# Two-layer graph attention with layer norm, MLP and residual add

A Trainium2 kernel in Tile, and a series of changes to it. Each change is traced through the code, then its result is given.

A first loop runs over 49 tiles of 128 nodes: the Vector engine takes the moments, TensorE spreads each mean over the partitions, and the centred, rectified features are multiplied by `w1` and stored in `table[1]`. `layer_edges` then runs once per layer over 196 groups of four 128-edge tiles: GpSimd gathers source rows ten groups ahead into `G`, `meet` and `join` fetch each edge's destination factor through `mask`, and `pair` sums the weighted rows by destination in `o_ps`. `gather_up` keeps a running sum whose 128 partitions stand for a window of 128 nodes that moves by 32 per group, and hands finished node tiles to `node.steps`, which writes `table[2]` in layer 1 and the output in layer 2. Pools with a fixed number of slots per tag hold the tiles, and Tile derives all semaphores from the accesses. `hold` tests whether the scores and the edge order suit this path, and `tc.If(pre2.is_bad)` runs `general` when they do not.

## The inputs

The reference program's inputs, by name, type and shape:

~~~text
x: float32 [6250, 768]
src: int32 [100000]
dst: int32 [100000]
L0_gnn_W1: float32 [768, 256]
L0_gnn_a_src1: float32 [4, 64]
L0_gnn_a_dst1: float32 [4, 64]
L0_gnn_b1: float32 [256]
L0_gnn_W2: float32 [256, 256]
L0_gnn_a_src2: float32 [1, 256]
L0_gnn_a_dst2: float32 [1, 256]
L0_gnn_b2: float32 [256]
L0_gnn_Wm1: float32 [256, 256]
L0_gnn_bm1: float32 [256]
L0_gnn_Wm2: float32 [256, 768]
L0_gnn_bm2: float32 [768]
~~~

## The kernel

This version passes the check below.

~~~python
from contextlib import ExitStack
from types import SimpleNamespace
import concourse.bass as bass
import concourse.tile as tile
from concourse import mybir
from concourse.bass import ds
from concourse.masks import make_identity
from concourse._compat import with_exitstack
F32 = mybir.dt.float32
BF16 = mybir.dt.bfloat16
I32 = mybir.dt.int32
AF = mybir.ActivationFunctionType
ALU = mybir.AluOpType
AX = mybir.AxisListType
P = 128
N = 6250
E = 100000
IN_DIM = 768
HID = 256
OUT_DIM = 768
SLOPE = 0.2
EPS = 1e-5
BIG = 1e30
NT = -(-N // P)
NQ = 4 * NT
TPG = 4
NG = NQ
LEAD = 2 * P
EP = NG * TPG * P
NET = NG * TPG
FIRST = LEAD // P
LAST = -(-(LEAD + E) // P)
NU = NG // 2
AHEAD = 10
PAD_DST = 1 << 20
LIMIT = 20.0
TPC = 8
CH = P * TPC
NCH = EP // CH
@with_exitstack
def kernel_body(
    ctx: ExitStack,
    tc: tile.TileContext,
    x: bass.AP,
    xT: bass.AP,
    src_cols: bass.AP,
    dst_cols: bass.AP,
    dst_rows: bass.AP,
    W1: bass.AP,
    W1T: bass.AP,
    A1: bass.AP,
    b1: bass.AP,
    W2: bass.AP,
    W2T: bass.AP,
    A2: bass.AP,
    b2: bass.AP,
    Wm1: bass.AP,
    bm1: bass.AP,
    Wm2: bass.AP,
    bm2: bass.AP,
    out: bass.AP,
):
    nc = tc.nc
    KI = IN_DIM // P
    KH = HID // P
    def pool(name, bufs, **kw):
        return ctx.enter_context(tc.tile_pool(name=name, bufs=bufs, **kw))
    const = pool("const", 1)
    dram = pool("dram", 1, space=bass.MemoryType.DRAM)
    edges_stack = ExitStack()
    ps = edges_stack.enter_context(tc.tile_pool(name="ps", bufs=2, space=bass.MemoryType.PSUM))
    def bcast(src, n, off=0):
        return bass.AP(tensor=src.tensor, offset=src.offset + off, ap=[[0, P], [1, n]])
    ident = const.tile([P, P], F32, name="ident")
    make_identity(nc, ident)
    iota = const.tile([P, P], F32, name="iota")
    nc.gpsimd.iota(iota, pattern=[[1, P]], base=0, channel_multiplier=0,
                   allow_small_or_imprecise_dtypes=True)
    pidx = const.tile([P, 1], F32, name="pidx")
    nc.gpsimd.iota(pidx, pattern=[[0, 1]], base=0, channel_multiplier=1,
                   allow_small_or_imprecise_dtypes=True)
    wbase = const.tile([P, NG, TPG], F32, name="wbase")
    nc.gpsimd.iota(wbase, pattern=[[32, NG], [0, TPG]], base=-64, channel_multiplier=0,
                   allow_small_or_imprecise_dtypes=True)
    iota_ps = ps.tile([P, P], F32, name="iota_ps", bufs=1)
    nc.vector.tensor_copy(iota_ps, iota)
    eps_c = const.tile([P, 1], F32, name="eps_c")
    nc.vector.memset(eps_c, EPS)
    ones_c = const.tile([P, 1], F32, name="ones_c")
    nc.vector.memset(ones_c, 1.0)
    keep = const.tile([P, 4], F32, name="keep")
    nc.vector.memset(keep, 1.0)
    for k in range(4):
        nc.vector.memset(keep[32 * k:32 * k + 32, k:k + 1], 0.0)
    src_i = const.tile([P, NET], I32, name="src_i")
    dst_f = const.tile([P, NET], F32, name="dst_f")
    dcol = const.tile([P, NET], F32, name="dcol")
    dmod_d = dram.tile([NCH, CH], BF16, name="dmod_d")
    flags = const.tile([P, 4], F32, name="flags")
    heads = {1: 4, 2: 1}
    RW = {1: 4 * (HID // 4 + 1), 2: HID + 2}
    TW = {1: RW[1] + 4, 2: RW[2]}
    table, sd = {}, {}
    for layer, H in heads.items():
        table[layer] = dram.tile([NT * P, TW[layer]], F32, name=f"table{layer}")
        sd[layer] = const.tile([P, NT, 2 * H], F32, name=f"sd{layer}")
    def with_scores(ps, wp, W, WT, A, K, H, name):
        loaded = weights_in(wp, WT, A, K, H, name)
        w = wp.tile([P, K, HID + 2 * H], F32, name=name)
        nc.sync.dma_start(w[:, :, :HID], W.rearrange("(k p) f -> p k f", p=P))
        scores_in(ps, w, *loaded, K, H)
        return w
    def weights_in(wp, WT, A, K, H, name):
        a = wp.tile([P, KH, 2 * H], F32, name=f"{name}a")
        nc.scalar.dma_start(a, A.rearrange("(j p) h -> p j h", p=P))
        wt = wp.tile([P, KH, K * P], F32, name=f"{name}T")
        nc.sync.dma_start(wt, WT.rearrange("(j p) f -> p j f", p=P))
        return wt, a
    def scores_in(ps, w, wt, a, K, H):
        p = ps.tile([P, K, 2 * H], F32, name="aps", tag="e")
        for k in range(K):
            for j in range(KH):
                nc.tensor.matmul(p[:, k], wt[:, j, k * P:(k + 1) * P], a[:, j],
                                 start=(j == 0), stop=(j == KH - 1))
        nc.vector.tensor_copy(w[:, :, HID:], p)
    def runs(n):
        return [(a, b) for a, b in ((0, n // 16 * 16), (n // 16 * 16, n)) if a < b]
    def load_x(xp, i):
        n = min(P, N - i * P)
        t = xp.tile([P, IN_DIM], F32, name="xt", tag="xt")
        if n < P:
            nc.vector.memset(t, 0.0)
        for a, b in runs(n):
            nc.sync.dma_start(t[a:b], x[i * P + a:i * P + b])
        return t, n
    def heads_row(row):
        return row[:, :RW[1]].rearrange("p (h c) -> p h c", h=4)
    def edge_places(ones):
        dst_i = ones.tile([P, NET], I32, name="dst_i")
        dri = ones.tile([NCH, CH], I32, name="dri")
        for to, of in ((dst_i, dst_cols), (dri, dst_rows), (src_i, src_cols)):
            nc.sync.dma_start(to, of)
            yield
            yield
        for layer in bT:
            with nc.allow_non_contiguous_dma(reason="256 numbers"):
                nc.sync.dma_start(bT[layer], {1: b1, 2: b2}[layer].rearrange("(k p) -> p k", p=P))
            yield
        drm = ones.tile([NCH, CH], BF16, name="drm")
        for d, n, w, to, f in ((dst_i, P, NET, dcol, dst_f), (dri, NCH, CH, drm, None)):
            m = ones.tile([n, w], I32, name=f"m{n}")
            nc.vector.tensor_scalar(m, d, P - 1, None, ALU.bitwise_and)
            yield
            if f is None:
                f = ones.tile([n, w], F32, name=f"f{n}")
            nc.vector.tensor_copy(f, d)
            yield
            far = ones.tile([n, w], F32, name=f"far{n}")
            nc.vector.tensor_scalar(far, f, float(N), 256.0, ALU.is_ge, ALU.mult)
            yield
            nc.vector.tensor_add(to, far, m)
            yield
        nc.sync.dma_start(dmod_d, drm)
    bT = {layer: const.tile([P, KH], F32, name=f"bT{layer}") for layer in (1, 2)}
    gp = edges_stack.enter_context(tc.tile_pool(name="gathered", bufs=AHEAD + 2))
    rowsp = edges_stack.enter_context(tc.tile_pool(name="rows", bufs=3))
    maskp = edges_stack.enter_context(tc.tile_pool(name="masks", bufs=5))
    mask_d = dram.tile([NU * P, 8 * P], BF16, name="mask_d")
    edges_stack.enter_context(tc.manual_schedule())
    with tc.tile_pool(name="w1p", bufs=1) as wp, tc.tile_pool(name="x1", bufs=6) as xp, \
            tc.tile_pool(name="wk1", bufs=3) as wk, tc.tile_pool(name="once", bufs=1) as ones:
        xs, xTs, means, cents, rs = {}, {}, {}, {}, {}
        def fetch_x(i):
            xs[i], _ = load_x(xp, i)
        def fetch_xT(i):
            xTs[i] = xp.tile([P, KI, P], F32, name="xTt")
            nc.sync.dma_start(xTs[i], xT[i].rearrange("p (k n) -> p k n", k=KI))
        def moments(i):
            xt = xs.pop(i)
            stats = wk.tile([P, 2, nc.vector.BN_STATS_DIM], F32, name="stats")
            for j in range(2):
                nc.vector.bn_stats(stats[:, j], xt[:, j * 384:(j + 1) * 384])
            mv = wk.tile([P, 2], F32, name="mv")
            nc.vector.bn_aggr(mv, stats)
            std = wk.tile([P, 1], F32, name="std")
            nc.scalar.activation(std, mv[:, 1:2], AF.Sqrt, bias=eps_c)
            rstd = wk.tile([P, 1], F32, name="rstd", bufs=4)
            means[i] = mv, std, rstd
        def spread_means(i):
            mv, _, rstd = means[i]
            m_ps = ps.tile([P, P], F32, name="mean_ps", tag="n")
            nc.tensor.matmul(m_ps, mv[:, 0:1].to_broadcast([P, P]), ident, start=True, stop=True)
            means[i] = m_ps, rstd
        def centre(i):
            m_ps, rstd = means.pop(i)
            c = wk.tile([P, KI, P], F32, name="cent")
            nc.vector.tensor_sub(c, xTs.pop(i), m_ps.unsqueeze(1).to_broadcast([P, KI, P]))
            r = wk.tile([P, KI, P], F32, name="r")
            nc.scalar.activation(r, c, AF.Relu)
            rs[i] = r, rstd
        def features1(i):
            r, rstd = rs.pop(i)
            h_ps = ps.tile([P, HID + 8], F32, name="h_ps", tag="o", bufs=3)
            for k in range(KI):
                nc.tensor.matmul(h_ps, r[:, k], w1[:, k], start=(k == 0), stop=(k == KI - 1))
            return h_ps, rstd
        def keep1(i, h_ps, rstd):
            row = wk.tile([P, TW[1]], F32, name="row")
            nc.gpsimd.memset(heads_row(row)[:, :, HID // 4:], 1.0)
            nc.scalar.activation(heads_row(row)[:, :, :HID // 4],
                                 h_ps[:, :HID].rearrange("p (h c) -> p h c", h=4), AF.Copy,
                                 scale=rstd)
            nc.scalar.activation(sd[1][:, i], h_ps[:, HID:], AF.Copy, scale=rstd)
            nc.gpsimd.tensor_copy(row[:, RW[1]:], sd[1][:, i, :4])
            nc.sync.dma_start(table[1][i * P:(i + 1) * P], row)
        fetch_x(0)
        loaded = weights_in(wp, W1T, A1, KI, 4, "w1")
        fetch_xT(0)
        w1 = wp.tile([P, KI, HID + 8], F32, name="w1")
        nc.sync.dma_start(w1[:, :, :HID], W1.rearrange("(k p) f -> p k f", p=P))
        for i in range(1, 5):
            fetch_x(i)
            fetch_xT(i)
        pieces = edge_places(ones)
        for i in range(-3, NT):
            if i == 0:
                scores_in(ps, w1, *loaded, KI, 4)
            if 0 <= i:
                if i + 5 < NT:
                    fetch_x(i + 5)
                    fetch_xT(i + 5)
                h = features1(i)
            if i + 3 < NT:
                moments(i + 3)
            if 0 <= i + 2 < NT:
                _, std, rstd = means[i + 2]
                nc.vector.reciprocal(rstd, std)
                spread_means(i + 2)
            if 0 <= i + 1 < NT:
                centre(i + 1)
            if 0 <= i:
                keep1(i, *h)
                if i >= 1:
                    next(pieces, None)
    def prepare(wk, layer, H):
        s, d = sd[layer][:, :, :H], sd[layer][:, :, H:]
        rho = wk.tile([P, NT, H], F32, name="rho")
        nc.scalar.activation(rho, d, AF.Exp, scale=SLOPE - 1.0)
        parts = wk.tile([P, NT, H, 3], BF16, name="parts")
        nc.vector.tensor_copy(parts[:, :, :, 0], rho)
        r1 = wk.tile([P, NT, H], F32, name="r1")
        nc.vector.tensor_sub(r1, rho, parts[:, :, :, 0])
        nc.vector.tensor_copy(parts[:, :, :, 1], r1)
        r2 = wk.tile([P, NT, H], F32, name="r2")
        nc.vector.tensor_sub(r2, r1, parts[:, :, :, 1])
        nc.vector.tensor_copy(parts[:, :, :, 2], r2)
        win = wk.tile([P, NG + 4, 3 * H], BF16, name="win")
        pv = parts.rearrange("p n h k -> p n (h k)").unsqueeze(2)
        for q in range(4):
            r = slice(32 * q, 32 * q + 32)
            to = win[r, q:q + NG].rearrange("p (n j) k -> p n j k", j=4)
            of = pv[r].to_broadcast([32, NT, 4, 3 * H])
            if q % 2:
                nc.scalar.activation(to, of, AF.Copy)
            else:
                nc.vector.tensor_copy(to, of)
        nc.vector.memset(win[64:96, 0:2], 0.0)
        nc.vector.memset(win[96:128, 0:3], 0.0)
        nc.vector.memset(win[0:32, NG:NG + 4], 0.0)
        e1 = wk.tile([P, NT, H], F32, name="e1")
        nc.scalar.activation(e1, s, AF.Exp)
        e2 = wk.tile([P, NT, H], F32, name="e2")
        nc.scalar.activation(e2, s, AF.Exp, scale=SLOPE)
        v = wk.tile([P, NT, H], F32, name="v")
        nc.vector.tensor_mul(v, e2, rho)
        own = wk.tile([P, NT, H], F32, name="own")
        nc.vector.tensor_max(own, v, e1)
        nc.vector.tensor_reduce(flags[:, layer - 1:layer], sd[layer].rearrange("p n k -> p (n k)"),
                                AX.X, ALU.max, apply_absolute_value=True)
        return SimpleNamespace(win=win, own=own)
    drow, mask = {}, {}
    def fetch_rows(r):
        if r < NET // 16:
            drow[r] = rowsp.tile([P, 16 * P], BF16, name="drow")
            nc.sync.dma_start(drow[r], bcast(dmod_d, 16 * P, r * 16 * P))
    def fetch_mask(u):
        if u < NU:
            mask[u] = maskp.tile([P, 8 * P], BF16, name="mask")
            nc.sync.dma_start(mask[u], mask_d[u * P:(u + 1) * P])
    def layer_edges(layer, H, node, pre, matched):
        C = HID // H
        with tc.tile_pool(name=f"eg{layer}", bufs=2) as eg, \
                tc.tile_pool(name=f"hw{layer}", bufs=4) as hwp, \
                tc.tile_pool(name=f"sum{layer}", bufs=4) as sums, \
                tc.tile_pool(name=f"sm{layer}", bufs=4) as sm:
            G, hot, e_ps, o_ps = {}, {}, {}, {}
            def tiles(g):
                return range(max(TPG * g, FIRST) - TPG * g, min(TPG * g + TPG, LAST) - TPG * g)
            def gather(g):
                if not 0 <= g < NG:
                    return
                G[g] = gp.tile([P, TPG, max(TW.values())], F32, name="G")[:, :, :TW[layer]]
                for t in tiles(g):
                    k = TPG * g + t
                    nc.gpsimd.indirect_dma_start(
                        out=G[g][:, t], out_offset=None, in_=table[layer],
                        in_offset=bass.IndirectOffsetOnAxis(ap=src_i[:, k:k + 1], axis=0))
            def both(u):
                return tiles(2 * u)[0], TPG + tiles(2 * u + 1)[-1] + 1
            def make_mask(u):
                if not 0 <= u < NU:
                    return
                if layer == 2:
                    return fetch_mask(u + 1)
                a, b = (t * P for t in both(u))
                mask[u] = maskp.tile([P, 8 * P], BF16, name="mask")
                if u == 0:
                    nc.vector.memset(mask[u][:, :a], 0.0)
                at = u % 2 * 8 * P
                nc.vector.tensor_scalar(mask[u][:, a:b], drow[u // 2][:, at + a:at + b], pidx, None,
                                        ALU.is_equal)
                nc.sync.dma_start(mask_d[u * P:(u + 1) * P], mask[u])
            def make_hot(g):
                if layer == 2 or not 0 <= g < NG:
                    return
                T = tiles(g)
                k, n = TPG * g + T[0], len(T)
                hot[g] = eg.tile([P, TPG, P], F32, name="hot", bufs=3)
                nc.vector.tensor_tensor(
                    hot[g][:, T[0]:T[0] + n], iota_ps.unsqueeze(1).to_broadcast([P, n, P]),
                    dcol[:, k:k + n].unsqueeze(2).to_broadcast([P, n, P]), ALU.is_equal)
            def meet(u):
                if not 0 <= u < NU:
                    return
                e_ps[u] = ps.tile([P, 8, 6 * H], F32, name="e_ps", tag="e")
                m = mask.pop(u)
                for t in range(*both(u)):
                    nc.tensor.matmul(e_ps[u][:, t, :3 * H], m[:, t * P:(t + 1) * P],
                                     pre.win[:, 2 * u + t // TPG + 1], start=True, stop=True)
            def join(u):
                if not 0 <= u < NU:
                    return
                T = slice(*both(u))
                nc.vector.tensor_reduce(
                    e_ps[u][:, T, 3 * H:4 * H],
                    e_ps[u][:, T, :3 * H].rearrange("p t (h k) -> p t h k", k=3), AX.X, ALU.add)
            def pair(g, p):
                if 2 * p not in tiles(g):
                    return
                T = slice(2 * p, 2 * p + 2)
                sc = G[g][:, T, RW[1]:] if layer == 1 else G[g][:, T, HID:HID + 1]
                e1 = sm.tile([P, 2, H], F32, name="e1")
                nc.scalar.activation(e1, sc, AF.Exp)
                e2 = sm.tile([P, 2, H], F32, name="e2")
                nc.scalar.activation(e2, sc, AF.Exp, scale=SLOPE)
                at = TPG * (g % 2) + 2 * p
                rho, v, w = (e_ps[g // 2][:, at:at + 2, k * H:(k + 1) * H] for k in range(3, 6))
                nc.vector.tensor_mul(v, e2, rho)
                if layer == 2:
                    w = sm.tile([P, 2, H], F32, name="w")
                    nc.vector.tensor_max(w, v, e1)
                    hw = hwp.tile([P, 2, P], F32, name="hw")
                    for t in range(2):
                        k = TPG * g + 2 * p + t
                        nc.vector.tensor_scalar(hw[:, t], iota_ps, dcol[:, k:k + 1], w[:, t],
                                                ALU.is_equal, ALU.mult)
                else:
                    nc.vector.tensor_max(w, v, e1)
                    hw = hwp.tile([P, 2, H, C + 1], F32, name="hw")
                    nc.vector.tensor_mul(
                        hw, G[g][:, T, :RW[1]].rearrange("p t (h c) -> p t h c", h=H),
                        w.unsqueeze(3).to_broadcast([P, 2, H, C + 1]))
                if g not in o_ps:
                    o_ps[g] = ps.tile([P, RW[layer]], F32, name="o_ps", tag="o", bufs=3)
                for t in range(2):
                    k = 2 * p + t
                    if layer == 2:
                        l, r = hw[:, t], G[g][:, k]
                    else:
                        l, r = hot[g][:, k], hw[:, t].rearrange("p h c -> p (h c)")
                    nc.tensor.matmul(o_ps[g], l, r[:, :RW[layer]], start=(k == tiles(g)[0]),
                                     stop=(k == TPG - 1))
            done, run, late = {}, {}, []
            def gather_up(g):
                if not 0 <= g < NG:
                    return
                acc = sums.tile([P, RW[layer]], F32, name="acc")
                last = g == NG - 1
                if g == 0:
                    nc.vector.tensor_copy(acc, o_ps.pop(g))
                else:
                    k = (g + 1) % 4
                    nc.vector.scalar_tensor_tensor(acc, run[0], ones_c if last else keep[:, k:k + 1],
                                                   o_ps.pop(g), ALU.mult, ALU.add)
                run[0] = acc
                t, q = divmod(g - 2, 4)
                if last:
                    late.append(node.steps(t, acc))
                elif 0 <= t < NT - 1:
                    if q == 0:
                        done[t] = sums.tile([P, RW[layer]], F32, name="sum", bufs=3)
                    r = slice(32 * q, 32 * q + 32)
                    nc.scalar.activation(done[t][r], acc[r], AF.Copy)
                    if q == 3:
                        late.append(node.steps(t, done.pop(t)))
            def advance():
                for step in list(late):
                    if next(step, 0) == 0:
                        late.remove(step)
            if layer == 1:
                for r in range(3):
                    fetch_rows(r)
                for u in range(2):
                    make_mask(u)
            make_hot(0)
            for g in range(AHEAD):
                gather(g)
            matched()
            meet(0)
            join(0)
            for g in range(NG):
                u, odd = divmod(g, 2)
                gather(g + AHEAD)
                pair(g, 0)
                advance()
                make_hot(g + 1)
                if odd:
                    join(u + 1)
                else:
                    if g % 4 == 0:
                        if layer == 1:
                            fetch_rows(g // 4 + 3)
                        node.prefetch(g // 4)
                    else:
                        node.ahead(g // 4)
                    meet(u + 1)
                    make_mask(u + 2)
                pair(g, 1)
                advance()
                gather_up(g - 1)
                G.pop(g)
                hot.pop(g, None)
                if layer == 1 and g == NG - 3:
                    for k in range(3):
                        fetch_mask(k)
            gather_up(NG - 1)
            while late:
                advance()
    def turn(o):
        p = ps.tile([P, KH, P], F32, name="tp", tag="n")
        for j in range(KH):
            nc.tensor.transpose(p[:, j], o[:, j * P:(j + 1) * P], ident)
        return p
    def straighten(wk, layer, p):
        rT = wk.tile([P, KH, P], F32, name="rT")
        for j in range(KH):
            nc.scalar.activation(rT[:, j], p[:, j], AF.Relu, bias=bT[layer][:, j:j + 1])
        return rT
    with tc.tile_pool(name="w2p", bufs=1) as wp, tc.tile_pool(name="wk2", bufs=2) as wk:
        w2 = []
        class Node1:
            rows, mine = {}, {}
            def prefetch(self, t):
                self.rows[t] = wk.tile([P, RW[1]], F32, name="row1", bufs=3)
                nc.sync.dma_start(self.rows[t], table[1][t * P:(t + 1) * P, :RW[1]])
            def ahead(self, t):
                C = HID // 4
                self.mine[t] = wk.tile([P, 4, C + 1], F32, name="mine")
                nc.vector.tensor_mul(self.mine[t], heads_row(self.rows.pop(t)),
                                     pre1.own[:, t].unsqueeze(2).to_broadcast([P, 4, C + 1]))
            def steps(self, t, sum_):
                C = HID // 4
                all_ = wk.tile([P, 4, C + 1], F32, name="all_")
                nc.vector.tensor_add(all_, self.mine.pop(t), sum_.rearrange("p (h c) -> p h c", h=4))
                rden = wk.tile([P, 4], F32, name="rden")
                nc.vector.reciprocal(rden, all_[:, :, C])
                o = wk.tile([P, HID], F32, name="o")
                nc.vector.tensor_mul(o.rearrange("p (h c) -> p h c", h=4), all_[:, :, :C],
                                     rden.unsqueeze(2).to_broadcast([P, 4, C]))
                p = turn(o)
                yield 1
                rT = straighten(wk, 1, p)
                h_ps = ps.tile([P, HID + 2], F32, name="h_ps", tag="n")
                for k in range(KH):
                    nc.tensor.matmul(h_ps, rT[:, k], w2[0][:, k], start=(k == 0), stop=(k == KH - 1))
                yield 1
                row = wk.tile([P, TW[2]], F32, name="row2")
                nc.scalar.activation(row[:, :HID + 1], h_ps[:, :HID + 1], AF.Copy)
                nc.vector.memset(row[:, HID + 1:], 1.0)
                nc.sync.dma_start(table[2][t * P:(t + 1) * P], row)
                nc.scalar.activation(sd[2][:, t], h_ps[:, HID:], AF.Copy)
        with tc.tile_pool(name="pre1", bufs=1) as pre:
            pre1 = prepare(pre, 1, 4)
            layer_edges(1, 4, Node1(), pre1,
                        lambda: w2.append(with_scores(ps, wp, W2, W2T, A2, KH, 1, "w2")))
    with tc.tile_pool(name="wmp", bufs=1) as wp, tc.tile_pool(name="x3", bufs=3) as xp, \
            tc.tile_pool(name="wk3", bufs=2) as wk, tc.tile_pool(name="pre2", bufs=1) as pre:
        wm1 = wp.tile([P, KH, HID], F32, name="wm1")
        wm2 = wp.tile([P, KH, OUT_DIM], F32, name="wm2")
        bm1c = wp.tile([P, KH], F32, name="bm1c")
        bm2r = wp.tile([1, OUT_DIM], F32, name="bm2r")
        ones_r = wp.tile([1, P], F32, name="ones_r")
        half = OUT_DIM // 2
        pre2 = SimpleNamespace()
        bad_i = const.tile([1, 1], I32, name="bad_i")
        def matched():
            vars(pre2).update(vars(prepare(pre, 2, 1)))
            nc.scalar.dma_start(wm1, Wm1.rearrange("(k p) f -> p k f", p=P))
            nc.scalar.dma_start(wm2, Wm2.rearrange("(k p) f -> p k f", p=P))
            with nc.allow_non_contiguous_dma(reason="256 numbers"):
                nc.scalar.dma_start(bm1c, bm1.rearrange("(k p) -> p k", p=P))
            nc.scalar.dma_start(bm2r, bass.AP(tensor=bm2.tensor, offset=bm2.offset,
                                              ap=[[0, 1], [1, OUT_DIM]]))
            nc.vector.memset(ones_r, 1.0)
        def hold(ok):
            bad = ok.tile([P, 4], F32, name="bad")
            rel = ok.tile([P, NET], F32, name="rel")
            nc.vector.tensor_sub(rel, dst_f, wbase.rearrange("p g t -> p (g t)"))
            nc.vector.tensor_reduce(flags[:, 2:3], rel, AX.X, ALU.min)
            far = ok.tile([P, NET], F32, name="far")
            nc.vector.tensor_scalar(far, dst_f, float(N), -float(PAD_DST), ALU.is_ge, ALU.mult)
            rel2 = ok.tile([P, NET], F32, name="rel2")
            nc.vector.tensor_add(rel2, rel, far)
            nc.vector.tensor_reduce(flags[:, 3:4], rel2, AX.X, ALU.max)
            nc.vector.tensor_scalar(bad[:, 0:2], flags[:, 0:2], LIMIT, None, ALU.is_gt)
            nc.vector.tensor_scalar(bad[:, 2:3], flags[:, 2:3], 0.0, None, ALU.is_lt)
            nc.vector.tensor_scalar(bad[:, 3:4], flags[:, 3:4], float(P), None, ALU.is_ge)
            n_ps = ps.tile([1, 4], F32, name="n_ps", tag="n")
            nc.tensor.matmul(n_ps, ones_c, bad, start=True, stop=True)
            n_sb = ok.tile([1, 1], F32, name="n_sb")
            nc.vector.tensor_reduce(n_sb, n_ps, AX.X, ALU.add)
            nc.vector.tensor_scalar(bad_i, n_sb, 1.0, None, ALU.min)
        class Node2:
            rows, xs = {}, {}
            def prefetch(self, t):
                self.rows[t] = wk.tile([P, RW[2]], F32, name="row3", bufs=3)
                nc.sync.dma_start(self.rows[t], table[2][t * P:(t + 1) * P])
                n = min(P, N - t * P)
                self.xs[t] = xp.tile([P, IN_DIM], F32, name="xt", tag="xt"), n
                for a, b in runs(n):
                    nc.sync.dma_start(self.xs[t][0][a:b], x[t * P + a:t * P + b])
                if t == 3:
                    with tc.tile_pool(name="ok", bufs=1) as ok:
                        hold(ok)
                if t == 6:
                    pre2.is_bad = nc.values_load(bad_i, min_val=0, max_val=1)
            def ahead(self, t):
                pass
            def steps(self, t, sum_):
                xt, n = self.xs.pop(t)
                all_ = wk.tile([P, RW[2]], F32, name="all_")
                nc.vector.scalar_tensor_tensor(all_, self.rows.pop(t), pre2.own[:, t], sum_,
                                               ALU.mult, ALU.add)
                rden = wk.tile([P, 1], F32, name="rden")
                nc.vector.reciprocal(rden, all_[:, HID + 1:])
                yield 1
                o = wk.tile([P, HID], F32, name="o")
                nc.scalar.activation(o, all_[:, :HID], AF.Copy, scale=rden)
                p = turn(o)
                yield 1
                rT = straighten(wk, 2, p)
                m_ps = ps.tile([P, KH, P], F32, name="m_ps", tag="n")
                for j in range(KH):
                    for k in range(KH):
                        nc.tensor.matmul(m_ps[:, j], wm1[:, k, j * P:(j + 1) * P], rT[:, k],
                                         start=(k == 0), stop=(k == KH - 1))
                yield 1
                mT = wk.tile([P, KH, P], F32, name="mT")
                for j in range(KH):
                    nc.scalar.activation(mT[:, j], m_ps[:, j], AF.Relu, bias=bm1c[:, j:j + 1])
                y = wk.tile([P, 2, half], F32, name="y")
                y_ps = [None, None]
                for s in range(2):
                    y_ps[s] = ps.tile([P, half], F32, name="y_ps", tag="n")
                    nc.tensor.matmul(y_ps[s], ones_r, bm2r[:, s * half:(s + 1) * half],
                                     start=True, stop=False)
                    for j in range(KH):
                        nc.tensor.matmul(y_ps[s], mT[:, j], wm2[:, j, s * half:(s + 1) * half],
                                         start=False, stop=(j == KH - 1))
                    yield 1
                for s in range(2):
                    nc.vector.tensor_add(y[:n, s], y_ps[s][:n], xt[:n, s * half:(s + 1) * half])
                    if t == NT - 1:
                        for a, b in runs(n):
                            nc.sync.dma_start(out[t * P + a:t * P + b, s * half:(s + 1) * half],
                                              y[a:b, s])
                if t < NT - 1:
                    nc.sync.dma_start(out[t * P:t * P + n], y[:n].rearrange("p s f -> p (s f)"))
        layer_edges(2, 1, Node2(), pre2, matched)
    edges_stack.close()
    with tc.If(pre2.is_bad):
        general(ctx, tc, locals())
def general(ctx, tc, v):
    nc = tc.nc
    KH = HID // P
    const, dram, bcast, ident, sd, table = (
        v[k] for k in ("const", "dram", "bcast", "ident", "sd", "table"))
    NTP = NT + 1
    RWG = 4 * (HID // 4 + 1)
    with ExitStack() as own:
        def pool(name, bufs, **kw):
            return own.enter_context(tc.tile_pool(name=name, bufs=bufs, **kw))
        keepp = pool("gen", 1)
        sm = pool("gsm", 1)
        wk = pool("gwk", 1)
        ps = pool("gps", 2, space=bass.MemoryType.PSUM)
        gdram = pool("gdram", 1, space=bass.MemoryType.DRAM)
        pidx = keepp.tile([P, 2], F32, name="gpidx")
        nc.gpsimd.iota(pidx, pattern=[[P, 2]], base=0, channel_multiplier=1,
                       allow_small_or_imprecise_dtypes=True)
        iota2 = keepp.tile([P, 2 * P], F32, name="giota2")
        nc.gpsimd.iota(iota2, pattern=[[1, 2 * P]], base=0, channel_multiplier=0,
                       allow_small_or_imprecise_dtypes=True)
        first = keepp.tile([P, NTP], F32, name="gfirst")
        nc.gpsimd.iota(first, pattern=[[P, NTP]], base=0, channel_multiplier=0,
                       allow_small_or_imprecise_dtypes=True)
        dstf_d = gdram.tile([NCH, CH], F32, name="dstf_d")
        ends = keepp.tile([P, 2], F32, name="ends")
        with tc.tile_pool(name="gonce", bufs=1) as ones:
            dri = ones.tile([NCH, CH], I32, name="gdri")
            nc.sync.dma_start(dri, v["dst_rows"])
            drf = ones.tile([NCH, CH], F32, name="gdrf")
            nc.vector.tensor_copy(drf, dri)
            nc.sync.dma_start(dstf_d, drf)
            nc.vector.tensor_reduce(ends[:NCH, 0:1], drf, AX.X, ALU.min)
            far = ones.tile([NCH, CH], F32, name="gfar")
            nc.vector.tensor_scalar(far, drf, float(N), -float(PAD_DST), ALU.is_ge, ALU.mult)
            real = ones.tile([NCH, CH], F32, name="greal")
            nc.vector.tensor_add(real, drf, far)
            nc.vector.tensor_reduce(ends[:NCH, 1:2], real, AX.X, ALU.max)
        ends_i = keepp.tile([P, 2], I32, name="ends_i")
        nc.vector.tensor_copy(ends_i[:NCH], ends[:NCH])
        ends_t = keepp.tile([P, 2], I32, name="ends_t")
        nc.vector.tensor_scalar(ends_t[:NCH], ends_i[:NCH], 7, None, ALU.arith_shift_right)
        lohi_d = gdram.tile([NCH, 2], I32, name="lohi_d")
        nc.sync.dma_start(lohi_d, ends_t[:NCH])
        lohi = keepp.tile([1, NCH, 2], I32, name="lohi")
        nc.sync.dma_start(lohi, bass.AP(tensor=lohi_d.tensor, offset=lohi_d.offset,
                                        ap=[[0, 1], [2, NCH], [1, 2]]))
        acc = keepp.tile([P, NTP, RWG], F32, name="gacc")
        nc.gpsimd.memset(acc[:, NT], 0.0)
        st = keepp.tile([P, NTP, 2, 4], F32, name="gst")
        nc.gpsimd.memset(st[:, NT], 0.0)
        def keep_nodes(layer, H, i):
            C = HID // H
            if layer == 1:
                nc.sync.dma_start(acc[:, i], table[1][i * P:(i + 1) * P, :RWG])
            else:
                nc.sync.dma_start(acc[:, i, :HID], table[2][i * P:(i + 1) * P, :HID])
                nc.vector.memset(acc[:, i, HID:HID + 1], 1.0)
            nc.vector.tensor_copy(st[:, i, :, :H], sd[layer][:, i].rearrange("p (k h) -> p k h", k=2))
        def chunk(layer, H, c, b):
            C = HID // H
            idx = sm.tile([P, TPC], I32, name="idx")
            nc.sync.dma_start(idx, v["src_cols"][:, ds(c * TPC, TPC)])
            di = sm.tile([P, TPC], I32, name="di")
            nc.sync.dma_start(di, v["dst_cols"][:, ds(c * TPC, TPC)])
            df = sm.tile([P, TPC], F32, name="df")
            nc.vector.tensor_copy(df, di)
            TWl = v["TW"][layer]
            G = wk.tile([P, TPC, TWl], F32, name="G", tag="G")
            for t in range(TPC):
                nc.gpsimd.indirect_dma_start(
                    out=G[:, t], out_offset=None, in_=table[layer],
                    in_offset=bass.IndirectOffsetOnAxis(ap=idx[:, t:t + 1], axis=0))
            sc = G[:, :, RWG:] if layer == 1 else G[:, :, HID:HID + 1]
            s_in = sm.tile([P, H, TPC], F32, name="s_in")
            nc.scalar.activation(s_in, sc.rearrange("p t h -> p h t"), AF.Copy)
            s_ps = ps.tile([P, P], F32, name="s_ps", tag="tp")
            nc.tensor.transpose(s_ps[:H * TPC], s_in.rearrange("p h t -> p (h t)"), ident)
            s_sb = sm.tile([H * TPC, P], F32, name="s_sb")
            nc.scalar.activation(s_sb, s_ps[:H * TPC], AF.Copy)
            s_d = gdram.tile([H * TPC, P], F32, name="s_d", tag=f"s_d{layer}")
            nc.sync.dma_start(s_d, s_sb)
            drow = wk.tile([P, CH], F32, name="drow", tag="drow")
            nc.scalar.dma_start(drow, bcast(dstf_d[ds(c, 1)], CH))
            base = sm.tile([P, 1], F32, name="base")
            nc.vector.tensor_copy(base, first[:, ds(b, 1)])
            nid = sm.tile([P, 2], F32, name="nid")
            nc.vector.tensor_scalar(nid, pidx, base, None, ALU.add)
            drel = sm.tile([P, TPC], F32, name="drel")
            nc.vector.tensor_scalar(drel, df, base, None, ALU.subtract)
            mask = wk.tile([P, 2, CH], F32, name="mask", tag="mask")
            pen = wk.tile([P, 2, CH], BF16, name="pen", tag="pen")
            for w in range(2):
                nc.vector.tensor_scalar(mask[:, w], drow, nid[:, w:w + 1], None, ALU.is_equal)
                nc.vector.tensor_scalar(pen[:, w], drow, nid[:, w:w + 1], -BIG, ALU.not_equal, ALU.mult)
            hot = wk.tile([P, TPC, 2 * P], F32, name="hot", tag="hot")
            for t in range(TPC):
                nc.vector.tensor_scalar(hot[:, t], iota2, drel[:, t:t + 1], None, ALU.is_equal)
            top = sm.tile([P, 2, H], F32, name="top")
            junk = wk.tile([P, CH], F32, name="junk", tag="junk")
            for h in range(H):
                S = wk.tile([P, CH], F32, name="S", tag="S")
                nc.sync.dma_start(S, bcast(s_d, CH, h * CH))
                for w in range(2):
                    nc.vector.tensor_tensor_reduce(
                        out=junk, in0=pen[:, w], in1=S, scale=1.0, scalar=-BIG,
                        op0=ALU.add, op1=ALU.max, accum_out=top[:, w, h:h + 1])
            was = sm.tile([P, 2, 2, H], F32, name="was")
            nc.vector.tensor_copy(was, st[:, ds(b, 2), :, :H])
            new = sm.tile([P, 2, H], F32, name="new")
            nc.vector.tensor_max(new, was[:, :, 0], top)
            both = sm.tile([P, 2, 2, H], F32, name="both")
            nc.vector.tensor_add(both[:, :, 0], was[:, :, 0], was[:, :, 1])
            nc.vector.tensor_add(both[:, :, 1], new, was[:, :, 1])
            m = sm.tile([P, 2, 3, H], F32, name="m")
            bf = both.rearrange("p w k h -> p w (k h)")
            nc.vector.scalar_tensor_tensor(m[:, :, 0:2].rearrange("p w k h -> p w (k h)"),
                                           bf, SLOPE, bf, ALU.mult, ALU.max)
            nc.vector.tensor_copy(m[:, :, 2], was[:, :, 1])
            nc.vector.tensor_copy(st[:, ds(b, 2), 0, :H], new)
            fall = sm.tile([P, 2, H], F32, name="fall")
            nc.vector.tensor_sub(fall, m[:, :, 0], m[:, :, 1])
            fade = sm.tile([P, 2, H], F32, name="fade")
            nc.scalar.activation(fade, fall, AF.Exp)
            e_ps = ps.tile([P, TPC, 2, H], F32, name="e_ps", tag="mm")
            for t in range(TPC):
                for w in range(2):
                    nc.tensor.matmul(e_ps[:, t], mask[:, w, t * P:(t + 1) * P], m[:, w, 1:3],
                                     start=(w == 0), stop=(w == 1))
            z = sm.tile([P, TPC, H], F32, name="z")
            nc.vector.tensor_add(z, sc, e_ps[:, :, 1])
            l = sm.tile([P, TPC, H], F32, name="l")
            nc.vector.scalar_tensor_tensor(l, z, SLOPE, z, ALU.mult, ALU.max)
            d = sm.tile([P, TPC, H], F32, name="d")
            nc.vector.tensor_sub(d, l, e_ps[:, :, 0])
            dn = sm.tile([P, TPC, H], F32, name="dn")
            nc.vector.tensor_scalar(dn, d, 0.0, None, ALU.min)
            wt = sm.tile([P, TPC, H], F32, name="wt")
            nc.scalar.activation(wt, dn, AF.Exp)
            hw = wk.tile([P, TPC, H, C + 1], F32, name="hw", tag="hw")
            gv = (G[:, :, :RWG].rearrange("p t (h c) -> p t h c", h=H)[:, :, :, :C] if layer == 1
                  else G[:, :, :HID].unsqueeze(2))
            nc.vector.tensor_mul(hw[:, :, :, :C], gv,
                                 wt.unsqueeze(3).to_broadcast([P, TPC, H, C]))
            nc.scalar.activation(hw[:, :, :, C], wt, AF.Copy)
            n = H * (C + 1)
            kept = wk.tile([P, 2, RWG], F32, name="kept", tag="kept")
            nc.vector.tensor_mul(
                kept[:, :, :n].rearrange("p w (h c) -> p w h c", h=H),
                acc[:, ds(b, 2), :n].rearrange("p w (h c) -> p w h c", h=H),
                fade.unsqueeze(3).to_broadcast([P, 2, H, C + 1]))
            for w in range(2):
                o_ps = ps.tile([P, RWG], F32, name="o_ps", tag="o")
                for t in range(TPC):
                    nc.tensor.matmul(o_ps[:, :n], hot[:, t, w * P:(w + 1) * P],
                                     hw[:, t].rearrange("p h c -> p (h c)"),
                                     start=(t == 0), stop=(t == TPC - 1))
                nc.vector.tensor_add(kept[:, w, :n], kept[:, w, :n], o_ps[:, :n])
            nc.vector.tensor_copy(acc[:, ds(b, 2), :n], kept[:, :, :n])
        def edges(layer, H):
            with tc.For_i(0, NCH) as c:
                lo = nc.values_load(lohi[:, ds(c, 1), 0], min_val=0, max_val=NT - 1)
                hi = nc.values_load(lohi[:, ds(c, 1), 1], min_val=0, max_val=NT - 1)
                with tc.For_i(lo, hi + 1, 2) as b_any:
                    chunk(layer, H, c, nc.s_assert_within(b_any, 0, NT - 1))
        def turned(layer, H, i):
            C = HID // H
            av = acc[:, i, :H * (C + 1)].rearrange("p (h c) -> p h c", h=H)
            den = sm.tile([P, H], F32, name="den")
            nc.vector.tensor_scalar(den, av[:, :, C], 1e-16, None, ALU.add)
            rden = sm.tile([P, H], F32, name="rden")
            nc.vector.reciprocal(rden, den)
            o = wk.tile([P, HID], F32, name="o")
            nc.vector.tensor_mul(o.rearrange("p (h c) -> p h c", h=H), av[:, :, :C],
                                 rden.unsqueeze(2).to_broadcast([P, H, C]))
            p = ps.tile([P, KH, P], F32, name="tp", tag="tp")
            for j in range(KH):
                nc.tensor.transpose(p[:, j], o[:, j * P:(j + 1) * P], ident)
            rT = wk.tile([P, KH, P], F32, name="rT")
            for j in range(KH):
                nc.scalar.activation(rT[:, j], p[:, j], AF.Relu, bias=v["bT"][layer][:, j:j + 1])
            return rT
        for i in range(NT):
            keep_nodes(1, 4, i)
        edges(1, 4)
        w2 = v["with_scores"](ps, keepp, v["W2"], v["W2T"], v["A2"], KH, 1, "gw2")
        for i in range(NT):
            rT = turned(1, 4, i)
            h_ps = ps.tile([P, HID + 2], F32, name="h_ps", tag="mm")
            for k in range(KH):
                nc.tensor.matmul(h_ps, rT[:, k], w2[:, k], start=(k == 0), stop=(k == KH - 1))
            row = wk.tile([P, v["TW"][2]], F32, name="row2")
            nc.scalar.activation(row[:, :HID + 1], h_ps[:, :HID + 1], AF.Copy)
            nc.vector.memset(row[:, HID + 1:], 1.0)
            nc.sync.dma_start(table[2][i * P:(i + 1) * P], row)
            nc.scalar.activation(sd[2][:, i], h_ps[:, HID:], AF.Copy)
        for i in range(NT):
            keep_nodes(2, 1, i)
        edges(2, 1)
        wm1 = keepp.tile([P, KH, HID], F32, name="gwm1")
        nc.sync.dma_start(wm1, v["Wm1"].rearrange("(k p) f -> p k f", p=P))
        wm2 = keepp.tile([P, KH, OUT_DIM], F32, name="gwm2")
        nc.sync.dma_start(wm2, v["Wm2"].rearrange("(k p) f -> p k f", p=P))
        bm1c = keepp.tile([P, KH], F32, name="gbm1c")
        with nc.allow_non_contiguous_dma(reason="256 numbers"):
            nc.sync.dma_start(bm1c, v["bm1"].rearrange("(k p) -> p k", p=P))
        bm2b = keepp.tile([P, OUT_DIM], F32, name="gbm2b")
        nc.sync.dma_start(bm2b, bcast(v["bm2"], OUT_DIM))
        half = OUT_DIM // 2
        for i in range(NT):
            xt, n = v["load_x"](wk, i)
            nc.vector.tensor_add(xt, xt, bm2b)
            rT = turned(2, 1, i)
            m_ps = ps.tile([P, KH, P], F32, name="m_ps", tag="mm")
            for j in range(KH):
                for k in range(KH):
                    nc.tensor.matmul(m_ps[:, j], wm1[:, k, j * P:(j + 1) * P], rT[:, k],
                                     start=(k == 0), stop=(k == KH - 1))
            mT = wk.tile([P, KH, P], F32, name="mT")
            for j in range(KH):
                nc.scalar.activation(mT[:, j], m_ps[:, j], AF.Relu, bias=bm1c[:, j:j + 1])
            y = wk.tile([P, 2, half], F32, name="y")
            for s in range(2):
                y_ps = ps.tile([P, half], F32, name="y_ps", tag="e")
                for j in range(KH):
                    nc.tensor.matmul(y_ps, mT[:, j], wm2[:, j, s * half:(s + 1) * half],
                                     start=(j == 0), stop=(j == KH - 1))
                nc.vector.tensor_add(y[:, s], y_ps, xt[:, s * half:(s + 1) * half])
            nc.sync.dma_start(v["out"][i * P:i * P + n], y[:n].rearrange("p s f -> p (s f)"))
def kernel(**inputs):
    import numpy as np
    import concourse.bacc as bacc
    from concourse.bass_utils import run_bass_kernel_spmd
    pads = (LEAD, EP - LEAD - E)
    src = np.pad(np.asarray(inputs["src"]), pads)
    dst = np.pad(np.asarray(inputs["dst"]), pads, constant_values=PAD_DST)
    f = {k[len("L0_gnn_"):]: np.asarray(a) for k, a in inputs.items() if k.startswith("L0_gnn_")}
    def by_head(*vectors):
        H, C = vectors[0].shape
        a = np.zeros((H * C, len(vectors) * H), np.float32)
        for k, vec in enumerate(vectors):
            for h in range(H):
                a[h * C:(h + 1) * C, k * H + h] = vec[h]
        return a
    x = np.asarray(inputs["x"])
    arrays = {
        "x": x,
        "xT": np.pad(x, ((0, NT * P - N), (0, 0))).reshape(NT, P, IN_DIM // P, P)
                .transpose(0, 3, 2, 1).reshape(NT, P, IN_DIM),
        "src_cols": np.ascontiguousarray(src.reshape(-1, P).T),
        "dst_cols": np.ascontiguousarray(dst.reshape(-1, P).T),
        "dst_rows": dst.reshape(NCH, CH),
        "W1": f["W1"], "W1T": np.ascontiguousarray(f["W1"].T),
        "A1": by_head(f["a_src1"], f["a_dst1"]), "b1": f["b1"],
        "W2": f["W2"], "W2T": np.ascontiguousarray(f["W2"].T),
        "A2": by_head(f["a_src2"], f["a_dst2"]), "b2": f["b2"],
        "Wm1": f["Wm1"], "bm1": f["bm1"], "Wm2": f["Wm2"], "bm2": f["bm2"],
    }
    arrays = {f"in_{name}": np.ascontiguousarray(a) for name, a in arrays.items()}
    nc = bacc.Bacc("TRN2", target_bir_lowering=False, num_devices=1)
    args = [nc.dram_tensor(name, a.shape, mybir.dt.from_np(a.dtype), kind="ExternalInput").ap()
            for name, a in arrays.items()]
    args.append(nc.dram_tensor("out_0", (N, OUT_DIM), F32, kind="ExternalOutput").ap())
    with tile.TileContext(nc) as tc:
        kernel_body(tc, *args)
    r = run_bass_kernel_spmd(nc, [arrays], core_ids=[0])
    return r.results[0]["out_0"]
~~~

## The check

Each version is built for the chip and then run in the instruction-level simulator with its race detector on. The run must end, and the outputs must be finite and agree with the reference within bounds. A version can fail by a data race (a PSUM bank conflict among them), a semaphore race, a deadlock, NaN or inf, wrong values, a read of memory that it has not written, or a refusal by the build. The simulator fills memory that was never written with NaN and refuses most reads of bytes that still belong to an earlier tile. Tile gives a tile its slot at its first write; tiles of one tag take their slots in the order in which the code first writes them, while other ready work may be reordered; a deadlock over slots is found when the kernel is built.

## Change 1, to the kernel above

~~~diff
--- before.py
+++ after.py
@@ -325,7 +325,7 @@
                     return
                 T = tiles(g)
                 k, n = TPG * g + T[0], len(T)
-                hot[g] = eg.tile([P, TPG, P], F32, name="hot", bufs=3)
+                hot[g] = eg.tile([P, TPG, P], BF16, name="hot", bufs=3)
                 nc.vector.tensor_tensor(
                     hot[g][:, T[0]:T[0] + n], iota_ps.unsqueeze(1).to_broadcast([P, n, P]),
                     dcol[:, k:k + n].unsqueeze(2).to_broadcast([P, n, P]), ALU.is_equal)
~~~

The change stores the one-hot tile `hot` of layer 1 in BF16 instead of F32, leaving `hw` and `o_ps` in F32. Two things are to be checked: whether every value that `ALU.is_equal` writes to `hot` is exact in BF16, and whether the `nc.tensor.matmul` into `o_ps[g]` accepts the dtypes of `hot` and `hw` as its two operands.

`ALU.is_equal` yields 1.0 where `iota_ps` equals `dcol` and 0.0 elsewhere. The inputs are 0 to 127, or 256 for a padding edge, and both stay F32. The Trainium skill's VectorE page states that the engine computes in FP32, so only the result is converted to BF16. Zero and one are exact there, and the first place holds.

In layer 1 `pair` sets `l, r = hot[g][:, k], hw[:, t].rearrange("p h c -> p (h c)")` and passes both to `nc.tensor.matmul(o_ps[g], l, r[:, :RW[layer]], ...)`. The stationary operand is now BF16, while `hw` comes from `hwp.tile([P, 2, H, C + 1], F32, name="hw")`. A matmul with one float32 input needs float32 on both sides, and the F32 accumulator `o_ps` does not alter that.

The earlier matmuls in `meet` pair a BF16 `mask` with a BF16 `pre.win`. At `g = 0`, `tiles(0)` is `range(2, 4)`, so `pair(0, 0)` returns at once. `pair(0, 1)` reaches the matmul with `k = 2`, and the build stops at that first call.

Verdict: the build refuses it.

Result: the version was refused by the build.

~~~text
AssertionError: matmul: lhsT has dtype dt.bfloat16 and rhs dt.float32; when either input is float32 or float32r both must have the same dtype (the compiler back end fails NEFF generation with NCC_IBIR034 "Mixing of 32-bit and non-32-bit Matmult inputs not supported"); tensor_copy one operand into a tile of the other's dtype
  line 857, in kernel: kernel_body(tc, *args)
  line 494, in kernel_body: layer_edges(1, 4, Node1(), pre1,
  line 438, in layer_edges: pair(g, 1)
  line 381, in pair: nc.tensor.matmul(o_ps[g], l, r[:, :RW[layer]], start=(k == tiles(g)[0]),
~~~

## Change 2, to the kernel above

~~~diff
--- before.py
+++ after.py
@@ -73,6 +73,8 @@
         return bass.AP(tensor=src.tensor, offset=src.offset + off, ap=[[0, P], [1, n]])
     ident = const.tile([P, P], F32, name="ident")
     make_identity(nc, ident)
+    ident_b = const.tile([P, P], BF16, name="ident_b")
+    nc.gpsimd.tensor_copy(ident_b, ident)
     iota = const.tile([P, P], F32, name="iota")
     nc.gpsimd.iota(iota, pattern=[[1, P]], base=0, channel_multiplier=0,
                    allow_small_or_imprecise_dtypes=True)
@@ -117,12 +119,20 @@
         nc.sync.dma_start(wt, WT.rearrange("(j p) f -> p j f", p=P))
         return wt, a
     def scores_in(ps, w, wt, a, K, H):
+        nc.vector.tensor_copy(w[:, :, HID:], scores(ps, wt, a, K, H))
+    def scores(ps, wt, a, K, H):
         p = ps.tile([P, K, 2 * H], F32, name="aps", tag="e")
         for k in range(K):
             for j in range(KH):
                 nc.tensor.matmul(p[:, k], wt[:, j, k * P:(k + 1) * P], a[:, j],
                                  start=(j == 0), stop=(j == KH - 1))
-        nc.vector.tensor_copy(w[:, :, HID:], p)
+        return p
+    def in_parts(eng, parts, f, a, b):
+        eng.tensor_copy(parts[0], f)
+        eng.tensor_sub(a, f, parts[0])
+        eng.tensor_copy(parts[1], a)
+        eng.tensor_sub(b, a, parts[1])
+        eng.tensor_copy(parts[2], b)
     def runs(n):
         return [(a, b) for a, b in ((0, n // 16 * 16), (n // 16 * 16, n)) if a < b]
     def load_x(xp, i):
@@ -161,10 +171,21 @@
             nc.vector.tensor_add(to, far, m)
             yield
         nc.sync.dma_start(dmod_d, drm)
+        b = ones.tile([P, OUT_DIM // P], F32, name="b")
+        with nc.allow_non_contiguous_dma(reason="768 numbers"):
+            nc.sync.dma_start(b, bm2.rearrange("(p k) -> p k", p=P))
+        yield
+        bp = ones.tile([P, 3, OUT_DIM // P], BF16, name="bp")
+        rest = ones.tile([P, 2, OUT_DIM // P], F32, name="brest")
+        in_parts(nc.vector, [bp[:, k] for k in range(3)], b, rest[:, 0], rest[:, 1])
+        yield
+        with nc.allow_non_contiguous_dma(reason="768 numbers"):
+            nc.sync.dma_start(bm2_d.rearrange("s (p k) -> p s k", p=P), bp)
     bT = {layer: const.tile([P, KH], F32, name=f"bT{layer}") for layer in (1, 2)}
     gp = edges_stack.enter_context(tc.tile_pool(name="gathered", bufs=AHEAD + 2))
     rowsp = edges_stack.enter_context(tc.tile_pool(name="rows", bufs=3))
     maskp = edges_stack.enter_context(tc.tile_pool(name="masks", bufs=5))
+    bm2_d = dram.tile([3, OUT_DIM], BF16, name="bm2_d")
     mask_d = dram.tile([NU * P, 8 * P], BF16, name="mask_d")
     edges_stack.enter_context(tc.manual_schedule())
     with tc.tile_pool(name="w1p", bufs=1) as wp, tc.tile_pool(name="x1", bufs=6) as xp, \
@@ -185,11 +206,23 @@
             std = wk.tile([P, 1], F32, name="std")
             nc.scalar.activation(std, mv[:, 1:2], AF.Sqrt, bias=eps_c)
             rstd = wk.tile([P, 1], F32, name="rstd", bufs=4)
-            means[i] = mv, std, rstd
+            parts = None
+            if i >= 2:
+                parts = wk.tile([P, 3], BF16, name="mparts")
+                rest = wk.tile([P, 2], F32, name="mrest")
+                in_parts(nc.gpsimd, [parts[:, k:k + 1] for k in range(3)], mv[:, 0:1],
+                         rest[:, 0:1], rest[:, 1:2])
+            means[i] = mv, parts, std, rstd
         def spread_means(i):
-            mv, _, rstd = means[i]
+            mv, parts, std, rstd = means[i]
+            nc.vector.reciprocal(rstd, std)
             m_ps = ps.tile([P, P], F32, name="mean_ps", tag="n")
-            nc.tensor.matmul(m_ps, mv[:, 0:1].to_broadcast([P, P]), ident, start=True, stop=True)
+            if parts is None:
+                nc.tensor.matmul(m_ps, mv[:, 0:1].to_broadcast([P, P]), ident, start=True, stop=True)
+            else:
+                for k in range(3):
+                    nc.tensor.matmul(m_ps, parts[:, k:k + 1].to_broadcast([P, P]), ident_b,
+                                     start=(k == 0), stop=(k == 2))
             means[i] = m_ps, rstd
         def centre(i):
             m_ps, rstd = means.pop(i)
@@ -222,9 +255,12 @@
             fetch_x(i)
             fetch_xT(i)
         pieces = edge_places(ones)
-        for i in range(-3, NT):
-            if i == 0:
-                scores_in(ps, w1, *loaded, KI, 4)
+        moments(0)
+        spread_means(0)
+        sc1 = scores(ps, *loaded, KI, 4)
+        centre(0)
+        nc.vector.tensor_copy(w1[:, :, HID:], sc1)
+        for i in range(-2, NT):
             if 0 <= i:
                 if i + 5 < NT:
                     fetch_x(i + 5)
@@ -232,11 +268,9 @@
                 h = features1(i)
             if i + 3 < NT:
                 moments(i + 3)
-            if 0 <= i + 2 < NT:
-                _, std, rstd = means[i + 2]
-                nc.vector.reciprocal(rstd, std)
+            if 1 <= i + 2 < NT:
                 spread_means(i + 2)
-            if 0 <= i + 1 < NT:
+            if 1 <= i + 1 < NT:
                 centre(i + 1)
             if 0 <= i:
                 keep1(i, *h)
@@ -498,8 +532,8 @@
         wm1 = wp.tile([P, KH, HID], F32, name="wm1")
         wm2 = wp.tile([P, KH, OUT_DIM], F32, name="wm2")
         bm1c = wp.tile([P, KH], F32, name="bm1c")
-        bm2r = wp.tile([1, OUT_DIM], F32, name="bm2r")
-        ones_r = wp.tile([1, P], F32, name="ones_r")
+        bm2r = wp.tile([3, OUT_DIM], BF16, name="bm2r")
+        ones_r = wp.tile([3, P], BF16, name="ones_r")
         half = OUT_DIM // 2
         pre2 = SimpleNamespace()
         bad_i = const.tile([1, 1], I32, name="bad_i")
@@ -509,8 +543,7 @@
             nc.scalar.dma_start(wm2, Wm2.rearrange("(k p) f -> p k f", p=P))
             with nc.allow_non_contiguous_dma(reason="256 numbers"):
                 nc.scalar.dma_start(bm1c, bm1.rearrange("(k p) -> p k", p=P))
-            nc.scalar.dma_start(bm2r, bass.AP(tensor=bm2.tensor, offset=bm2.offset,
-                                              ap=[[0, 1], [1, OUT_DIM]]))
+            nc.scalar.dma_start(bm2r, bm2_d)
             nc.vector.memset(ones_r, 1.0)
         def hold(ok):
             bad = ok.tile([P, 4], F32, name="bad")
~~~

The change splits `bm2` and, from tile 2 on, the means into three BF16 parts for their matmuls, passes `bm2` through `bm2_d`, and moves the first tile's moments, mean and centring ahead of the loop. Two things are to be checked: whether `m_ps`, `sc1` and `rstd` are each written before use and get slots in the new order, and whether `y_ps` sums the BF16 parts and F32 products correctly in one group.

`moments(0)` reads `xs[0]`. `spread_means(0)` writes `rstd` and the first `m_ps`, and `scores` writes `sc1` into one of tag "e"'s two slots. `centre(0)` reads that `m_ps` and the copy into `w1[:, :, HID:]` reads `sc1` next, before `features1(0)` at `i = 0`. In the loop `spread_means(i + 2)` precedes `centre(i + 1)`: two `m_ps` are live in the two slots of tag "n", and the newer takes the one `centre(i)` read an iteration earlier. `rstd` lives from `spread_means` to `keep1`, three tiles in `bufs=4`.

`edge_places` has 18 yields and ends on the 19th `next(pieces, None)`. The loop makes 48, so `bm2_d` is filled before `matched` loads it, one part per partition. `ones_r` and `bm2r` are both BF16 over three partitions, so the `start=True` matmul leaves the sum of the parts in all 128 rows and 384 columns. Its successors have two F32 operands each. By the Trainium skill's PSUM page, a matmul without the first flag adds where the written bit is set. The 1,536 bytes fit one bank.

Verdict: it passes the check.

Result: the version passed the check.

## Change 3, on top of change 2

~~~diff
--- before.py
+++ after.py
@@ -419,33 +419,37 @@
                 if not 0 <= g < NG:
                     return
                 acc = sums.tile([P, RW[layer]], F32, name="acc")
-                last = g == NG - 1
                 if g == 0:
                     nc.vector.tensor_copy(acc, o_ps.pop(g))
                 else:
-                    k = (g + 1) % 4
-                    nc.vector.scalar_tensor_tensor(acc, run[0], ones_c if last else keep[:, k:k + 1],
+                    nc.vector.scalar_tensor_tensor(acc, run[0], keep[:, (g + 1) % 4:(g + 1) % 4 + 1],
                                                    o_ps.pop(g), ALU.mult, ALU.add)
                 run[0] = acc
-                t, q = divmod(g - 2, 4)
-                if last:
-                    late.append(node.steps(t, acc))
-                elif 0 <= t < NT - 1:
-                    if q == 0:
-                        done[t] = sums.tile([P, RW[layer]], F32, name="sum", bufs=3)
-                    r = slice(32 * q, 32 * q + 32)
-                    nc.scalar.activation(done[t][r], acc[r], AF.Copy)
-                    if q == 3:
-                        late.append(node.steps(t, done.pop(t)))
+                a = g - 2
+                if a < 0:
+                    return
+                t, q = divmod(a, 4)
+                if q == 0:
+                    done[t] = sums.tile([P, RW[layer]], F32, name="sum", bufs=3)
+                    node.prefetch(t)
+                if q == 2:
+                    node.ahead(t)
+                r = slice(32 * q, 32 * q + 32)
+                nc.scalar.activation(done[t][r], acc[r], AF.Copy)
+                if g == NG - 1:
+                    node.ahead(t)
+                    nc.vector.tensor_copy(done[t][64:], acc[64:])
+                    q = 3
+                if q == 3:
+                    late.append(node.steps(t, done.pop(t)))
             def advance():
                 for step in list(late):
                     if next(step, 0) == 0:
                         late.remove(step)
-            if layer == 1:
-                for r in range(3):
-                    fetch_rows(r)
-                for u in range(2):
-                    make_mask(u)
+            for r in range(3):
+                fetch_rows(r)
+            for u in range(2):
+                make_mask(u)
             make_hot(0)
             for g in range(AHEAD):
                 gather(g)
@@ -462,11 +466,7 @@
                     join(u + 1)
                 else:
                     if g % 4 == 0:
-                        if layer == 1:
-                            fetch_rows(g // 4 + 3)
-                        node.prefetch(g // 4)
-                    else:
-                        node.ahead(g // 4)
+                        fetch_rows(g // 4 + 3)
                     meet(u + 1)
                     make_mask(u + 2)
                 pair(g, 1)
~~~

The change moves `node.prefetch` and `node.ahead` into `gather_up`, collects the last node tile in `done`, and runs `fetch_rows` and the opening `make_mask` calls in both layers. Two things are to be checked: whether `done[NT - 1]` holds the full sum in every partition when `keep` is also applied at the last group, and whether the layer 2 fetches into `mask` and `drow` always find free slots.

Group `g` covers nodes from `32g - 64` to `32g + 63`, and `keep` clears quadrant `(g + 1) % 4` before the add. `gather_up(194)` has `a = 192`: it copies `acc[0:32]` into `done[48]` and prefetches tile 48. At `g = 195` quadrant 0 is cleared, but its nodes 6144 to 6175 lie below that window and are already copied. There `q` is 1, so partitions 32 to 63 are copied by the activation and 64 to 127 by `tensor_copy(done[t][64:], acc[64:])`. `node.ahead(48)` runs once, before `node.steps`. All 128 partitions are written.

Layer 1 ends with fetches of masks 0, 1, 2. Layer 2 opens with masks 1 and 2 again, which fills the five slots; layer 1's own masks have been read by then, the last by `meet(97)` at `g = 192`. Counted oldest first, `fetch_mask(3)` follows `meet(0)` and takes mask 0's slot. Fetches 4 and 5 take the unread first copies, released after their own DMA. Fetches 6 and 7 follow `meet(1)` and `meet(2)`; each later fetch `n` follows `meet(n - 5)`. In layer 2 `drow` has no reader, so each of its three slots frees once its load lands.

Verdict: it passes the check.

Result: the version passed the check.
